# First-block rebalancing: FFN weight-split slots moved later, and part of the attention normalisation shared between VectorE and GpSimd

A Trainium2 kernel in raw Bass, reviewed for correctness before it was run.

## The reference

~~~python
import numpy as np
import jax
import jax.numpy as jnp
def _softmax(x, axis=-1):
    return jax.nn.softmax(x, axis=axis)
def _gelu(x):
    return jax.nn.gelu(x, approximate=True)
def _silu(x):
    return jax.nn.silu(x)
def _sigmoid(x):
    return jax.nn.sigmoid(x)
def _layernorm(x, axis=-1, eps=1e-05):
    m = jnp.mean(x, axis=axis, keepdims=True)
    v = jnp.var(x, axis=axis, keepdims=True)
    return (x - m) / jnp.sqrt(v + eps)
def _scatter_add(tgt, idx, src, axis=0):
    return tgt.at[idx].add(src)
def _segment_sum(src, seg, n):
    return jax.ops.segment_sum(src, seg, n)
kernel_name = 'mk_lm_tower_d1_tok_ids2048_r4_0e961c'
def setup_inputs(seed: int=0):
    np.random.seed(seed)
    _w = jnp.asarray
    def _rec_inputs():
        import jax
        import jax.numpy as jnp
        _rk = jax.random.key(seed)
        x = jax.random.randint(jax.random.fold_in(_rk, 1), (2, 1024), 0, 128, jnp.int32)
        return x
    x = _rec_inputs()
    def _L0_tok_setup():
        import jax, jax.numpy as jnp
        import numpy as np
        VOCAB = 128
        D_VIS = 512
        D_TXT = 512
        EPS = 1e-06
        VOCAB_OFFSET = 0
        def rms_norm(x, weight, eps):
            xf = x.astype(jnp.float32)
            var = jnp.mean(xf * xf, axis=-1, keepdims=True)
            normed = xf * jax.lax.rsqrt(var + eps)
            if weight is not None:
                normed = normed * weight.astype(jnp.float32)
            return normed.astype(x.dtype)
        key = jax.random.key(seed)
        k_ids, k_emb, k_w, k_proj = jax.random.split(key, 4)
        input_ids = jax.random.randint(k_ids, (8, 1024), 0, VOCAB, dtype=jnp.int64)
        emb_table = jax.random.normal(k_emb, (VOCAB, D_VIS), dtype=jnp.float32) * 0.02
        norm_weight = jnp.ones((D_VIS,), dtype=jnp.float32) + 0.01 * jax.random.normal(k_w, (D_VIS,), dtype=jnp.float32)
        proj_weight = jax.random.normal(k_proj, (D_TXT, D_VIS), dtype=jnp.float32) * 0.02
        return {'input_ids': input_ids, 'emb_table': emb_table, 'norm_weight': norm_weight, 'proj_weight': proj_weight}
    _L0_tok_all = _L0_tok_setup()
    _L0_tok_in = {k: v for k, v in _L0_tok_all.items() if k in ('emb_table', 'norm_weight', 'proj_weight')}
    del _L0_tok_all
    def _L0_attn_setup():
        import math
        import jax, jax.numpy as jnp
        import numpy as np
        B, T, D = (2, 512, 512)
        NH, NKV = (32, 8)
        HD = D // NH
        key = jax.random.key(seed)
        kx, kq, kk, kv, ko = jax.random.split(key, 5)
        s = 1.0 / math.sqrt(D)
        return {'x': jax.random.normal(kx, (B, T, D), dtype=jnp.float32), 'wq': jax.random.normal(kq, (D, NH * HD), dtype=jnp.float32) * s, 'wk': jax.random.normal(kk, (D, NKV * HD), dtype=jnp.float32) * s, 'wv': jax.random.normal(kv, (D, NKV * HD), dtype=jnp.float32) * s, 'wo': jax.random.normal(ko, (NH * HD, D), dtype=jnp.float32) * s}
    _L0_attn_all = _L0_attn_setup()
    _L0_attn_in = {k: v for k, v in _L0_attn_all.items() if k in ('wq', 'wk', 'wv', 'wo')}
    del _L0_attn_all
    def _L0_ffn_setup():
        import jax, jax.numpy as jnp
        import numpy as np
        DIM_IN = 512
        DIM_HIDDEN = 2048
        key = jax.random.key(seed)
        k_x, k_g, k_u, k_d = jax.random.split(key, 4)
        s_in = 1.0 / np.sqrt(DIM_IN)
        s_hid = 1.0 / np.sqrt(DIM_HIDDEN)
        x = jax.random.normal(k_x, (4, 512, DIM_IN), dtype=jnp.float32)
        w_gate = jax.random.uniform(k_g, (DIM_HIDDEN, DIM_IN), jnp.float32, -s_in, s_in)
        w_up = jax.random.uniform(k_u, (DIM_HIDDEN, DIM_IN), jnp.float32, -s_in, s_in)
        w_down = jax.random.uniform(k_d, (DIM_IN, DIM_HIDDEN), jnp.float32, -s_hid, s_hid)
        return {'x': x, 'w_gate': w_gate, 'w_up': w_up, 'w_down': w_down}
    _L0_ffn_all = _L0_ffn_setup()
    _L0_ffn_in = {k: v for k, v in _L0_ffn_all.items() if k in ('w_gate', 'w_up', 'w_down')}
    del _L0_ffn_all
    return {'x': x, 'L0_tok_emb_table': _L0_tok_in['emb_table'], 'L0_tok_norm_weight': _L0_tok_in['norm_weight'], 'L0_tok_proj_weight': _L0_tok_in['proj_weight'], 'L0_attn_wq': _L0_attn_in['wq'], 'L0_attn_wk': _L0_attn_in['wk'], 'L0_attn_wv': _L0_attn_in['wv'], 'L0_attn_wo': _L0_attn_in['wo'], 'L0_ffn_w_gate': _L0_ffn_in['w_gate'], 'L0_ffn_w_up': _L0_ffn_in['w_up'], 'L0_ffn_w_down': _L0_ffn_in['w_down']}
def reference(x, L0_tok_emb_table, L0_tok_norm_weight, L0_tok_proj_weight, L0_attn_wq, L0_attn_wk, L0_attn_wv, L0_attn_wo, L0_ffn_w_gate, L0_ffn_w_up, L0_ffn_w_down):
    import jax
    import jax.numpy as jnp
    def _L0_tok_ref(input_ids, emb_table, norm_weight, proj_weight):
        import jax, jax.numpy as jnp
        import numpy as np
        VOCAB = 128
        D_VIS = 512
        D_TXT = 512
        EPS = 1e-06
        VOCAB_OFFSET = 0
        def rms_norm(x, weight, eps):
            xf = x.astype(jnp.float32)
            var = jnp.mean(xf * xf, axis=-1, keepdims=True)
            normed = xf * jax.lax.rsqrt(var + eps)
            if weight is not None:
                normed = normed * weight.astype(jnp.float32)
            return normed.astype(x.dtype)
        hard_emb = emb_table[input_ids - VOCAB_OFFSET]
        hard_emb_norm = rms_norm(hard_emb, norm_weight, EPS)
        proj = jnp.einsum('bsd,ed->bse', hard_emb_norm, proj_weight)
        return rms_norm(proj, None, EPS)
    def _L0_attn_ref(x, wq, wk, wv, wo):
        import math
        import jax, jax.numpy as jnp
        import numpy as np
        B, T, D = (2, 512, 512)
        NH, NKV = (32, 8)
        HD = D // NH
        bsz, seqlen, _ = x.shape
        q = (x @ wq).reshape(bsz, seqlen, NH, HD).transpose(0, 2, 1, 3)
        k = (x @ wk).reshape(bsz, seqlen, NKV, HD).transpose(0, 2, 1, 3)
        v = (x @ wv).reshape(bsz, seqlen, NKV, HD).transpose(0, 2, 1, 3)
        rep = NH // NKV
        k = jnp.repeat(k, rep, axis=1)
        v = jnp.repeat(v, rep, axis=1)
        att = jnp.einsum('bhqd,bhkd->bhqk', q.astype(jnp.float32), k.astype(jnp.float32)) / math.sqrt(HD)
        mask = jnp.triu(jnp.ones((seqlen, seqlen), dtype=bool), k=1)
        att = jnp.where(mask[None, None, :, :], -jnp.inf, att)
        att = jax.nn.softmax(att, axis=-1)
        y = jnp.einsum('bhqk,bhkd->bhqd', att, v.astype(jnp.float32)).astype(q.dtype)
        y = y.transpose(0, 2, 1, 3).reshape(bsz, seqlen, NH * HD)
        return y @ wo
    def _L0_ffn_ref(x, w_gate, w_up, w_down):
        import jax, jax.numpy as jnp
        import numpy as np
        DIM_IN = 512
        DIM_HIDDEN = 2048
        gate = jnp.einsum('bsd,hd->bsh', x, w_gate)
        up = jnp.einsum('bsd,hd->bsh', x, w_up)
        gated = jax.nn.silu(gate) * up
        return jnp.einsum('bsh,dh->bsd', gated, w_down)
    h = _L0_tok_ref(x, L0_tok_emb_table, L0_tok_norm_weight, L0_tok_proj_weight)
    h = h + _L0_attn_ref(_layernorm(h, axis=-1), L0_attn_wq, L0_attn_wk, L0_attn_wv, L0_attn_wo)
    h = h + _L0_ffn_ref(_layernorm(h, axis=-1), L0_ffn_w_gate, L0_ffn_w_up, L0_ffn_w_down)
    return h
_drawn_inputs = setup_inputs
def setup_inputs(seed=0):
    import zlib
    import numpy as np
    out = dict(_drawn_inputs(seed))
    spreads = {}
    factors = {}
    for name, (base, spread) in spreads.items():
        noise = np.random.default_rng([zlib.crc32(name.encode()), seed]).standard_normal(out[name].shape)
        drawn = base * np.exp(spread * noise) if base else spread * noise
        out[name] = jnp.asarray(drawn.astype(out[name].dtype))
    for name, factor in factors.items():
        out[name] = (out[name] * factor).astype(out[name].dtype)
    return out
~~~

## The kernel before

This version passed the check below.

Parts that the change does not touch are left out, as marked.

~~~python
import concourse.bass as bass
from concourse import mybir
from contextlib import ExitStack
ALU = mybir.AluOpType
ACT = mybir.ActivationFunctionType
AX = mybir.AxisListType
F32 = mybir.dt.float32
F16 = mybir.dt.float16
BF16 = mybir.dt.bfloat16
I32 = mybir.dt.int32
U32 = mybir.dt.uint32
ABSMAX = bass.bass_isa.ReduceOp.max
P = 128
B, SEQ, VOCAB, D = 2, 1024, 128, 512
HEADS, KV, HD = 32, 8, 16
HID = 2048
TOK = B * SEQ
DC = D // P
HC = HID // P
TILES = TOK // P
BLK = 256
TPB = BLK // P
BLOCKS = TOK // BLK
REP = HEADS // KV
UPT = KV
UPB = UPT * TPB
GW = REP * P
PVW = 2 * HD + 1
SLOTS = HC + 4 * TPB
CH = 1024
NCH = 24
SHIFT = 3 * CH
STK = 64
MROW = 48
RING = 3
POOL_HALVES = (6, 8, 10, 12, 14)
EPS_RMS, EPS_LN = 1e-6, 1e-5
NEG = -3.0e38
X_UP = 2.0 ** 11
C_UP = 32.0
ONE_K = 2.0 ** 14
SEEN_MAX = 1.5
TINY = 1e-30
FIRST_SLOTS = dict(yt=(13, 20), wo=(15, 21), ln=(16, 21), xhat=(16, 21), xn=(18, 22), fetch=(17, 22), m=(23, 3))
LATER_SLOTS = dict(yt=(13, 20), wo=(14, 21), ln=(15, 21), xhat=(16, 21), xn=(18, 23), fetch=(18, 22), m=(22, 3))
HI_FIRST = {16: 0, 17: 1, 19: 2, 20: 3, 21: 4, 22: 5}
LOW_FIRST = {18: (0,), 20: (1, 2), 21: (3,), 23: (4,)}
HI_NEXT = {-1: 5, 0: 6, 1: 7, 3: 8, 4: 9, 6: 10, 7: 11, 9: 12, 10: 13, 12: 14, 13: 15, 14: 16, 15: 17, 16: 18, 17: 19, 18: 20,
           19: 21, 20: 22, 21: 23}
FILL = {0: 4, 1: 3, **{s: 2 for s in range(2, 17)}, 17: 4, 18: 4, 19: 4, 20: 4, 21: 6, 22: 6}
GROUP_SLOTS = range(4, 12)
GRAM = {s: (6 * (s - 6), min(64, 6 * (s - 5))) for s in range(6, 17)}
DN_BOUND_SLOT, DN_RED_SLOT, DN_SCALE_SLOT = 18, 20, 3
RSQRT_MAGIC = float(0x5F3759DF - (1 << 22) - (1 << 31))
NEWTON = 3
def lm_block(nc, x_col, embT, emb, nw, projT, wqkv, wo, ffn_w, out, tok_tab, l_tab0, l_tab1, g_tab0, g_tab1):
    ctx = ExitStack()
    with ctx:
        def sb(name, width, dt):
            return ctx.enter_context(nc.sbuf_tensor(name, [P, width], dt))
        def sem(name):
            return ctx.enter_context(nc.semaphore(name))
        wbuf = sb("ffn_weights", 2 * NCH * CH + SHIFT, F16)
        gated = sb("gated_split", 2 * HC * BLK, F16)
        gth, gtl = (gated[:, i * HC * BLK:(i + 1) * HC * BLK].rearrange("p (j n) -> p j n", j=HC) for i in (0, 1))
        Wo = sb("wo_split", 2 * DC * D, F16)
        Woh, Wol = (Wo[:, i * DC * D:(i + 1) * DC * D].rearrange("p (c n) -> p c n", c=DC) for i in (0, 1))
        act = sb("xnT_and_h1", 2 * 4096 + 4 * 1024, F16)
        xTh, xTl = ([act[:, b * 2048 + i * 1024:b * 2048 + (i + 1) * 1024].rearrange("p (c n) -> p c n", c=DC)
                     for b in (0, 1)] for i in (0, 1))
        h1 = [act[:, 4096 + i * 1024:4096 + (i + 1) * 1024].bitcast(F32) for i in range(4)]
        QG = [sb(f"token_rows{i}", 3072, F16) for i in range(TPB)]
        h0g = [QG[k][:, 2048:3072].bitcast(F32) for k in range(TPB)]
        Qst = sb("q_stack", RING * 256, F16)
        E = [sb(f"weights{i}", GW, F32) for i in range(RING)]
        WT = sb("weights_split", 2 * RING * GW, F16)
        WTh, WTl = ([WT[:, (2 * r + i) * GW:(2 * r + i + 1) * GW] for r in range(RING)] for i in (0, 1))
        cT = sb("counts_T", TOK, F16)
        KstA = sb("k_stack_even", KV * P, F16)
        KstB = sb("k_stack_odd", KV * P, F16)
        Va = sb("v_hi_lo_one", KV * PVW, F16)
        Va3 = Va[:, :].rearrange("p (g c) -> p g c", g=KV)
        ident = sb("ident", P, F32)
        id16 = sb("ident16", P, F16)
        PVs = [sb(f"pv{i}", HEADS * PVW, F32) for i in range(TPB)]
        y = sb("y", D, F32)
        yT = sb("yT_split", 2 * D, F16)
        xn = sb("xn", D, F32)
        agth = sb("gate_work", 6 * BLK, F32)
        ag, g2, th = ([agth[:, (2 * i + j) * BLK:(2 * i + j + 1) * BLK] for j in (0, 1)] for i in (0, 1, 2))
        mL, mG = ([sb(f"max_{n}{i}", HEADS, F32) for i in range(TPB)] for n in ("local", "group"))
        rden = [sb(f"rden{i}", HEADS, F32) for i in range(TPB)]
        st = sb("ln_stats", 40, F32)
        sc = sb("scales", 64, F32)
        pm = sb("part_max", 64, F32)
        idx = sb("indices", 3 * TILES, I32)
        idx_x, idx_l, idx_g = (idx[:, i * TILES:(i + 1) * TILES] for i in range(3))
        def raw(i):
            return wbuf[:, 2 * i * CH + SHIFT:2 * (i + 1) * CH + SHIFT].bitcast(F32)
        def raw_pair(i):
            return wbuf[:, 4 * i * CH + SHIFT:4 * (i + 1) * CH + SHIFT].bitcast(F32)
        def half(i, h):
            return wbuf[:, i * 2 * CH + h * CH:i * 2 * CH + (h + 1) * CH]
        def gu_w(j, up, c, h):
            return half(j, h)[:, up * 512 + c * P:up * 512 + (c + 1) * P]
        def dn_w(j, h):
            return half(16 + j // 2, h)[:, (j % 2) * D:(j % 2 + 1) * D]
        outs = [wbuf[:, NCH * 2 * CH + i * 1024:NCH * 2 * CH + (i + 1) * 1024].bitcast(F32) for i in range(2)]
        g32 = gated[:, :].bitcast(F32)
        t_proj = g32[:, 0:2048].rearrange("p (k n) -> p k n", k=DC)
        t_projc = g32[:, 2048:4096].rearrange("p (k n) -> p k n", k=DC)
        L0 = g32[:, 0:4096]
        a32 = act[:, :].bitcast(F32)
        t_w = a32[:, 0:3072].rearrange("p (k n) -> p k n", k=DC)
        L1 = a32[:, 0:4096]
        t_wo = raw_pair(11)
        gpre = yT[:, :].bitcast(F32)
        e_emb, e_embT, e_pcT = (E[i][:, :] for i in range(3))
        t_eT = e_embT.rearrange("p (k u) -> p k u", k=DC)
        t_pcT = e_pcT.rearrange("p (k u) -> p k u", k=DC)
        t_row = WT[:, 0:3072]
        t_q = WT[:, 0:2048]
        t_h0 = WT[:, 2048:3072].bitcast(F32)
        t_QT = agth[:, 0:1024].bitcast(F16)
        t_on = raw(20).bitcast(F16)
        t_seen = raw(21).bitcast(F16)
        QGf = QG[1][:, :]
        t_tri = QGf[:, 0:640]
        t_onesrow = QGf[:, 512:640]
        t_kst = QGf[:, 640:1152]
        t_kb = QGf[:, 1152:3072]
        q0f = QG[0][:, :].bitcast(F32)
        t_iota_r = q0f[:, 0:128]
        t_cmp = q0f[:, 128:384]
        t_junk = raw_pair(9).bitcast(F16)
        t_sq = raw_pair(8).bitcast(F16)
# ... lines 137 to 155 left out
        ps = ctx.enter_context(nc.psum_tensor("banks", [P, 8 * 512], F32))
# ... lines 157 to 191 left out
        POWQ, POWV, POWWO, POWG, POWD = 40, 42, 43, 44, 47
# ... lines 193 to 230 left out
            sp.wait_ge(tab["wo_lo"], 1)
            load_pair(11)
            write_groups(1)
            for t in range(TILES):
                sp.wait_ge(fin_rdy, t + 1)
                sp.dma_start(out[t * P:(t + 1) * P, :], outs[t % 2]).then_inc(stored[t % 2], 16)
            for k in range(TPB):
                sp.wait_ge(stored[k], 16 * BLOCKS)
        @block.gpsimd
        def _(pool):
            g = nc.gpsimd
            g.iota(t_iota_r, [[1, P]], base=0, channel_multiplier=0, allow_small_or_imprecise_dtypes=True)
            g.iota(t_u256, [[1, 1]], base=0, channel_multiplier=1, allow_small_or_imprecise_dtypes=True).then_inc(consts, 1)
            g.memset(t_tri, 1.0)
            g.memset(ident[:, :], 0.0)
            g.memset(id16[:, :], 0.0).then_inc(consts, 1)
            g.memset(t_one1, 1.0).then_inc(consts, 1)
            pool.wait_ge(consts, 3)
            g.affine_select(out=t_tri[:, 0:512], in_=t_tri[:, 0:512], compare_op=ALU.is_ge, fill=0.0, base=0,
                            pattern=[[1, 512]], channel_multiplier=-1).then_inc(consts, 1)
            g.affine_select(out=id16[:, :], in_=id16[:, :], compare_op=ALU.not_equal, fill=1.0, base=0,
                            pattern=[[-1, P]], channel_multiplier=1).then_inc(consts, 1)
            g.affine_select(out=ident[:, :], in_=ident[:, :], compare_op=ALU.not_equal, fill=1.0, base=0,
                            pattern=[[-1, P]], channel_multiplier=1).then_inc(consts, 1)
            g.memset(t_q, 0.0).then_inc(tab["zeroed"], 1)
            g.memset(t_kst, 0.0)
            kst = t_kst.rearrange("p (g c) -> p g c", g=KV)
            g.memset(Va3[:, :, 2 * HD:PVW], 1.0).then_inc(tab["zeroed"], 1)
            pool.wait_ge(tab["zeroed"], 2)
            g.memset(kst[:, :, MROW:MROW + 2], ONE_K).then_inc(tab["zeroed"], 1)
            for kk in (KstA[:, :], KstB[:, :], *KbA):
                g.memset(kk, 0.0)
            for kk in KbB:
                last = g.memset(kk, 0.0)
            last.then_inc(tab["zeroed"], 1)
            pool.wait_ge(tab["bounds"], 3)
            g.partition_all_reduce(pm[:, 36:40], pm[:, 32:36], P, ABSMAX).then_inc(tab["reduced"], 1)
            def fetch_rows(t):
                k = t % TPB
                if t >= TPB:
                    pool.wait_ge(h1_rdy, t - TPB + 1)
                g.indirect_dma_start(out=QG[k][:, :].bitcast(F32), out_offset=None, in_=tok_tab,
                                     in_offset=bass.IndirectOffsetOnAxis(ap=idx_x[:, t:t + 1].bitcast(U32), axis=0)
                                     ).then_inc(rows_in[k], 16)
            def fetch_max(t):
                k = t % TPB
                if t >= TPB:
                    pool.wait_ge(m_rdy, t - TPB + 1)
                g.indirect_dma_start(out=mL[k][:, :], out_offset=None, in_=(l_tab0, l_tab1)[t * P // SEQ],
                                     in_offset=bass.IndirectOffsetOnAxis(ap=idx_l[:, t:t + 1].bitcast(U32), axis=0)
                                     ).then_inc(mL_in[k], 16)
                g.indirect_dma_start(out=mG[k][:, :], out_offset=None, in_=(g_tab0, g_tab1)[t * P // SEQ],
                                     in_offset=bass.IndirectOffsetOnAxis(ap=idx_g[:, t:t + 1].bitcast(U32), axis=0)
                                     ).then_inc(mG_in[k], 16)
            pool.wait_ge(tab["gu_max"], 1)
            g.partition_all_reduce(pm[:, 44:46], pm[:, 40:42], P, ABSMAX).then_inc(tab["gu_red"], 1)
            pool.wait_ge(tok_out, 16)
            pool.wait_ge(tab["index"], 1)
            fetch_rows(0)
            for i in range(4):
                pool.wait_ge(l_out[0][i], 16)
            pool.wait_ge(g_out[0], 16)
            fetch_max(0)
            fetch_max(1)
            pool.wait_ge(tab["s_tab"], 2)
            fetch_rows(1)
            def split_high(i):
                pool.wait_ge(ffn_in[i // 2], 16)
                if i == 16:
                    pool.wait_ge(tab["dn_scaled"], 1)
                pool.wait_ge(split_lo, i - 1)
                g.tensor_scalar(half(i, 0)[:, 512:1024], raw(i)[:, 512:1024], s_u if i < 16 else s_d, None,
                                ALU.mult).then_inc(split_hi_up, 1)
            def phase(n, att, ffn, m):
                at = FIRST_SLOTS if n == 0 else LATER_SLOTS
                for s in range(SLOTS):
                    if ffn and 1 <= s <= HC:
                        j = s - 1
                        i = m * HC + j
                        pool.wait_ge(gt_hi, i + 1)
                        g.tensor_tensor(gtl[:, j, :], g2[j % 2], gth[:, j, :], ALU.subtract).then_inc(gt_lo, 1)
                    if att and 1 <= s <= UPB:
                        V = n * UPB + s - 1
                        pool.wait_ge(wt_hi, V + 1)
                        g.tensor_tensor(WTl[V % RING], E[V % RING][:, :], WTh[V % RING], ALU.subtract).then_inc(wt_lo, 1)
                    if att and n > 0 and 5 <= s < UPB + 5 and s % 2 == 1:
                        k, i = divmod((s - 5) // 2, 4)
                        t = n * TPB + k
                        pool.wait_ge(pv_ev, 4 * t + i + 1)
                        pool.wait_ge(yt_rdy, t)
                        w = 2 * REP * PVW
                        pv = PVs[k][:, i * w:(i + 1) * w].rearrange("p (h c) -> p h c", c=PVW)
                        yv = y[:, i * P:(i + 1) * P].rearrange("p (h d) -> p h d", d=HD)
                        g.tensor_tensor(yv, pv[:, :, 0:HD], pv[:, :, HD:2 * HD], ALU.add).then_inc(num_rdy, 1)
                        pool.wait_ge(num_rdy, 4 * t + i + 1)
                        pool.wait_ge(rd_rdy, 4 * t + i + 1)
                        last = g.tensor_tensor(yv, yv, rden[k][:, 8 * i:8 * i + 8].unsqueeze(2).broadcast_to([P, 8, HD]), ALU.mult)
                        if i == 3:
                            last.then_inc(y_rdy, 1)
                    for k in range(TPB):
                        t = n * TPB + k
                        if att and s == at["fetch"][k] and t + TPB < TILES:
                            if t + TPB == TILES // B:
                                pool.wait_ge(g_out[1], 16)
                                for i in range(4):
                                    pool.wait_ge(l_out[1][i], 16)
                            fetch_rows(t + TPB)
                            fetch_max(t + TPB)
                    if n == 1:
                        if HI_NEXT.get(s) in POOL_HALVES:
                            split_high(HI_NEXT[s])
                    if n == 0 and s == DN_RED_SLOT:
                        pool.wait_ge(tab["dn_max"], 1)
                        g.partition_all_reduce(pm[:, 51:52], pm[:, 50:51], P, ABSMAX).then_inc(tab["dn_red"], 1)
            phase(0, True, False, 0)
            for n in range(1, BLOCKS):
                phase(n, True, True, n - 1)
            phase(BLOCKS, False, True, BLOCKS - 1)
        @block.scalar
        def _(actq):
            a = nc.scalar
            for k in range(DC):
                actq.wait_ge(proj_in[k], 16)
                a.activation(t_junk[:, 512 * k:512 * (k + 1)], t_proj[:, k, :], ACT.Copy, scale=-1.0 / D,
                             accum_out=t_pmean[:, k:k + 1]).then_inc(tab["pmean"], 1)
            actq.wait_ge(emb_in, 16)
            a.activation(t_junk[:, 2048:2560], e_emb, ACT.Square, accum_out=st[:, 0:1]).then_inc(tab["ssq"], 1)
            for i in range(4):
                actq.wait_ge(tab["counts"], i + 1)
                a.activation(cT[:, i * 512:(i + 1) * 512], bank[i], ACT.Copy, scale=C_UP).then_inc(tab["counts_ev"], 1)
                a.activation(t_seen[:, i * 512:(i + 1) * 512], bank[i], ACT.Sign,
                             accum_out=t_nseen[:, i:i + 1]).then_inc(tab["nseen"], 1)
            actq.wait_ge(w_in, 16)
            a.activation(t_junk[:, 2560:3072].rearrange("p (k n) -> p k n", k=DC), t_w[:, :, 128:256], ACT.Square,
                         accum_out=pm[:, 34:35]).then_inc(tab["bounds"], 1)
            actq.wait_ge(tab["pcT"], 1)
            a.activation(e_pcT, bank[5], ACT.Copy).then_inc(tab["pcT_ev"], 1)
            def squares(i):
                actq.wait_ge(ffn_in[i], 16)
                src = raw_pair(i).rearrange("p (c m n) -> p m c n", c=2, m=2)
                for m in range(2):
                    u = 2 * i + m
                    if u >= 2:
                        actq.wait_ge(tab["gu_sq"], u - 1)
                    a.activation(t_sq[:, (2 + u % 2) * CH:(3 + u % 2) * CH].rearrange("p (c n) -> p c n", c=2), src[:, m],
                                 ACT.Square, accum_out=pm[:, u:u + 1]).then_inc(tab["gu_sq"], 1)
            actq.wait_ge(wo_in, 16)
            a.activation(t_sq[:, 0:2 * CH], t_wo, ACT.Square, accum_out=pm[:, 35:36]).then_inc(tab["bounds"], 1)
            squares(0)
            kst = t_kst.rearrange("p (g c d) -> p g c d", g=KV, d=HD)
            actq.wait_ge(tab["kv"], 1)
            actq.wait_ge(tab["cols"], 1)
            actq.wait_ge(tab["zeroed"], 4)
            kv3 = bank[6][:, 0:256].rearrange("p (i g d) -> p i g d", i=2, d=HD)
            for c in (0, 2):
                a.activation(kst[:, :, c, :], kv3[:, 0], ACT.Copy, scale=r_k).then_inc(tab["kh"], 1)
            a.activation(Va3[:, :, 0:HD], kv3[:, 1], ACT.Copy, scale=r_v).then_inc(tab["vh"], 1)
            qt = t_q.rearrange("p (h c d) -> p h c d", h=HEADS, d=HD)
            actq.wait_ge(tab["qm"], 1)
            q3 = bank[7].rearrange("p (h d) -> p h d", d=HD)
            for c in (0, 1):
                a.activation(qt[:, :, c, :], q3, ACT.Copy, scale=r_q).then_inc(tab["qh"], 1)
            a.activation(t_h0, bank[4], ACT.Copy, scale=c_a).then_inc(tab["h0"], 1)
            squares(1)
            actq.wait_ge(tab["h0"], 1)
            actq.wait_ge(tab["qlow"], 1)
            a.dma_start(tok_tab, t_row.bitcast(F32)).then_inc(tok_out, 16)
            actq.wait_ge(tab["qT"], 1)
            a.activation(t_QT[:, 0:1024], bank16[6], ACT.Copy).then_inc(tab["qT_ev"], 1)
            actq.wait_ge(tab["scaled"], 1)
            a.activation(Wo[:, 0:DC * D], t_wo, ACT.Copy, scale=s_wo).then_inc(tab["wo_hi"], 1)
# ... lines 402 to 421 left out
            def phase(n, att, ffn, m):
                at = FIRST_SLOTS if n == 0 else LATER_SLOTS
                for s in range(SLOTS):
# ... lines 425 to 431 left out
                    if att and s < UPB:
                        V = n * UPB + s
# ... lines 434 to 441 left out
                    if att and 1 <= s <= UPB:
                        V = n * UPB + s - 1
# ... lines 444 to 446 left out
                        a.activation(WTh[V % RING], E[V % RING][:, :], ACT.Copy).then_inc(wt_hi, 1)
                    if att and 4 <= s < UPB + 4 and s % 2 == 0:
                        i = (s - 4) // 2
                        k, gp = divmod(i, 4)
                        actq.wait_ge(pv_rdy, n * UPB + 2 * i + 2)
                        t = n * TPB + k
                        if gp == 0 and t >= TPB:
# ... lines 454 to 456 left out
                    for k in range(TPB):
                        t = n * TPB + k
                        if att and s == at["yt"][k]:
                            actq.wait_ge(yt_rdy, t + 1)
                            if t > 0:
# ... lines 462 to 465 left out
                            a.activation(yT[:, 0:D], tail(t), ACT.Copy).then_inc(yt_hi, 1)
                        if att and s == at["xn"][k]:
                            actq.wait_ge(xt_rdy, t + 1)
                            if t == 0:
# ... lines 470 to 476 left out
                    if n == 0:
                        if s in HI_FIRST:
                            split_high(HI_FIRST[s])
                    if n == 1 and s in HI_NEXT:
                        split_high(HI_NEXT[s])
            phase(0, True, False, 0)
            for n in range(1, BLOCKS):
# ... lines 484 to 486 left out
        def _(dve):
# ... lines 488 to 611 left out
            def scan(b):
                L = (L0, L1)[b].rearrange("p (i j h) -> p i j h", i=16, j=8)
                S = ps[:, :].rearrange("p (h j i) -> p i j h", h=HEADS, j=8)
# ... lines 615 to 621 left out
            def group_step(j, b=1):
                G = gpre[:, b * 256:(b + 1) * 256].rearrange("p (j h) -> p j h", j=8)
                if j == 0:
                    v.memset(G[:, 0, :], NEG).then_inc(tab["gstep"], 1)
                else:
                    L = (L0, L1)[b].rearrange("p (i j h) -> p i j h", i=16, j=8)
# ... lines 628 to 646 left out
            def down_scale():
                dve.wait_ge(tab["dn_red"], 1)
                root_powers(POWD, 51, 1)
                v.tensor_scalar(s_d, sc[:, 60:61], 2.0 ** 14, None, ALU.mult)
                v.tensor_scalar(c_out, c_gu, pw(POWD), 2.0 ** -11, ALU.mult, ALU.mult).then_inc(tab["dn_scaled"], 1)
            scan(0)
            for j in range(8):
                group_step(j, 0)
            weight_bounds()
            scan(1)
            def split_low(i):
                dve.wait_ge(split_hi, i + 1)
                if i in POOL_HALVES:
                    dve.wait_ge(split_hi_up, POOL_HALVES.index(i) + 1)
                if i > 0:
                    dve.wait_ge(split_lo, i)
                if i < 16:
                    v.scalar_tensor_tensor(half(i, 1)[:, 0:512], raw(i)[:, 0:512], s_g, half(i, 0)[:, 0:512],
                                           ALU.mult, ALU.subtract)
                    v.scalar_tensor_tensor(half(i, 1)[:, 512:1024], raw(i)[:, 512:1024], s_u, half(i, 0)[:, 512:1024],
                                           ALU.mult, ALU.subtract).then_inc(split_lo, 1)
                else:
                    v.scalar_tensor_tensor(half(i, 1), raw(i), s_d, half(i, 0), ALU.mult, ALU.subtract).then_inc(split_lo, 1)
            def place_max(t):
                k = t % TPB
                u = 16 * (t // TPB + 1)
                dve.wait_ge(mL_in[k], u)
                dve.wait_ge(mG_in[k], u)
                v.tensor_tensor(mL[k][:, :], mL[k][:, :], mG[k][:, :], ALU.max).then_inc(mstep, 1)
                dve.wait_ge(mstep, 2 * t + 1)
                dve.wait_ge(rows_in[k], u)
                at = QG[k][:, 0:2048].rearrange("p (h a c) -> p a h c", a=2, c=STK)
                mm = mL[k][:, :].rearrange("p (a h) -> p a h", a=2)
                v.tensor_scalar(at[:, :, :, MROW], mm, -1.0 / ONE_K, None, ALU.mult).then_inc(mstep, 1)
                dve.wait_ge(mstep, 2 * t + 2)
                v.scalar_tensor_tensor(at[:, :, :, MROW + 1], mm, -1.0 / ONE_K, at[:, :, :, MROW], ALU.mult,
                                       ALU.subtract).then_inc(m_rdy, 1)
            def stack(V):
                dve.wait_ge(q_tr, V + 1)
                if V >= RING:
                    dve.wait_ge(scores, V - RING + 1)
                r = V % RING
                v.tensor_copy(Qst[:, r * 256:(r + 1) * 256], b_Q[:, 0:256]).then_inc(q_st, 1)
            def store_rows(t):
                k = t % TPB
                dve.wait_ge(dn_rdy, t + 1)
                if t >= TPB:
                    dve.wait_ge(stored[k], 16 * (t // TPB))
                v.scalar_tensor_tensor(outs[k], f_bank[1 + k], c_out, h1[t % 4], ALU.mult, ALU.add).then_inc(fin_rdy, 1)
            def phase(n, att, ffn, m):
                at = FIRST_SLOTS if n == 0 else LATER_SLOTS
                for s in range(SLOTS):
                    if n == 2 and s == 0:
                        store_rows(0)
                    if n >= 2 and s == 0:
                        store_rows(n * TPB - 3)
                    if att and s + 1 < UPB:
                        stack(n * UPB + s + 1)
                    if ffn and 1 <= s <= HC:
                        j = s - 1
                        i = m * HC + j
                        dve.wait_ge(th_rdy, i + 1)
                        v.scalar_tensor_tensor(ag[j % 2], th[j % 2], 1.0, f_bank[j % 3][:, 0:BLK], ALU.add,
                                               ALU.mult).then_inc(a_rdy, 1)
                        dve.wait_ge(a_rdy, i + 1)
                        if i > 1:
                            dve.wait_ge(gt_lo, i - 1)
                        v.scalar_tensor_tensor(g2[j % 2], f_bank[j % 3][:, BLK:2 * BLK], 2.0 ** -54, ag[j % 2],
                                               ALU.mult, ALU.mult).then_inc(g2_rdy, 1)
                    if att and s < UPB:
                        V = n * UPB + s
                        t = n * TPB + s // UPT
                        dve.wait_ge(exp_done, V + 1)
                        w = E[V % RING][:, :].rearrange("p (h n) -> p h n", h=REP)
                        v.scalar_tensor_tensor(w, w, SEEN_MAX, cT[:, t * P:(t + 1) * P].unsqueeze(1).broadcast_to([P, REP, P]),
                                               ALU.min, ALU.mult).then_inc(w_rdy, 1)
                    if att and 5 <= s < UPB + 5 and s % 2 == 1:
                        k, i = divmod((s - 5) // 2, 4)
                        t = n * TPB + k
                        dve.wait_ge(pv_ev, 4 * t + i + 1)
                        if t >= TPB:
                            dve.wait_ge(y_rdy, t - TPB + 1)
                        w = 2 * REP * PVW
                        v.reciprocal(rden[k][:, 8 * i:8 * i + 8], PVs[k][:, i * w:(i + 1) * w]
                                     .rearrange("p (h c) -> p h c", c=PVW)[:, :, 2 * HD]).then_inc(rd_rdy, 1)
                        if n == 0:
                            if t > 0:
                                dve.wait_ge(yt_rdy, t)
                            pv = PVs[k][:, i * w:(i + 1) * w].rearrange("p (h c) -> p h c", c=PVW)
                            yv = y[:, i * P:(i + 1) * P].rearrange("p (h d) -> p h d", d=HD)
                            v.tensor_tensor(yv, pv[:, :, 0:HD], pv[:, :, HD:2 * HD], ALU.add).then_inc(num_rdy, 1)
                            dve.wait_ge(num_rdy, 4 * t + i + 1)
                            dve.wait_ge(rd_rdy, 4 * t + i + 1)
                            last = v.tensor_tensor(yv, yv, rden[k][:, 8 * i:8 * i + 8].unsqueeze(2).broadcast_to([P, 8, HD]),
                                                   ALU.mult)
                            if i == 3:
                                last.then_inc(y_rdy, 1)
                    for k in range(TPB):
                        t = n * TPB + k
                        if att and s == at["yt"][k]:
                            dve.wait_ge(yt_hi, t + 1)
                            v.tensor_tensor(yT[:, D:2 * D], tail(t), yT[:, 0:D], ALU.subtract).then_inc(yt_lo, 1)
                        if att and s == at["ln"][k]:
                            dve.wait_ge(wo_rdy, t + 1)
                            if t == 0:
                                for i in range(4):
                                    dve.wait_ge(l_out[1][i], 16)
                            if t >= 4:
                                dve.wait_ge(fin_rdy, t - 3)
                            v.scalar_tensor_tensor(h1[t % 4], tail(t), c_vo, h0g[k], ALU.mult, ALU.add).then_inc(h1_rdy, 1)
                            dve.wait_ge(h1_rdy, t + 1)
                            link(v.bn_stats(st[:, 26:32], h1[t % 4]))
                            link(v.bn_aggr(st[:, 32:34], st[:, 26:32]))
                            link(v.tensor_scalar(st[:, 34:35], st[:, 33:34], 0.5, 0.5 * EPS_LN, ALU.mult, ALU.add))
                        if att and s == at["xhat"][k]:
                            rsqrt(st[:, 34:35], st[:, 35:36], st[:, 36:37])
                            if t > 0:
                                dve.wait_ge(xt_rdy, t)
                            v.tensor_scalar(xn[:, :], h1[t % 4], st[:, 32:33], st[:, 35:36], ALU.subtract,
                                            ALU.mult).then_inc(xn_rdy, 1)
                        if att and s == at["xn"][k]:
                            dve.wait_ge(xt_hi, t + 1)
                            v.scalar_tensor_tensor(xTl[n % 2][:, :, k * P:(k + 1) * P], tail(t).rearrange("p (c n) -> p c n", c=DC),
                                                   X_UP, xTh[n % 2][:, :, k * P:(k + 1) * P], ALU.mult, ALU.subtract).then_inc(xt_lo, 1)
                    if att and s == at["m"][0] and n + 1 < BLOCKS:
                        place_max((n + 1) * TPB)
                    if att and n > 0 and s == at["m"][1]:
                        place_max(n * TPB + 1)
                    if ffn and m > 0 and s == 20:
                        store_rows(m * TPB)
                    if att and s == 23 and n + 1 < BLOCKS:
                        stack((n + 1) * UPB)
                    if n == 0:
                        for i in LOW_FIRST.get(s, ()):
                            split_low(i)
                        if s in GROUP_SLOTS:
                            group_step(s - GROUP_SLOTS[0])
                    if n == 1 and s - 1 in HI_NEXT:
                        split_low(HI_NEXT[s - 1])
                    if n == 0 and s == 0:
                        place_max(1)
                    if n == 0 and s == DN_BOUND_SLOT:
                        down_bound()
                    if n == 1 and s == DN_SCALE_SLOT:
                        down_scale()
            place_max(0)
            stack(0)
            phase(0, True, False, 0)
            for n in range(1, BLOCKS):
                phase(n, True, True, n - 1)
            phase(BLOCKS, False, True, BLOCKS - 1)
            store_rows(TILES - 1)
        @block.tensor
        def _(pe):
            t = nc.tensor
            on = t_on.rearrange("p (t u) -> p t u", t=TILES)
            pe.wait_ge(consts, 4)
            pe.wait_ge(tab["onehot"], 1)
            per = SEQ // P
            for q in range(4):
                b, top = divmod(q, 2)
                for e in range(4 * (top + 1)):
                    src = on[:, b * per + e, :]
                    if e < 4 * top:
                        last = t.matmul(bank[q], src, t_tri[:, P:P + 512], start=e == 0, stop=False)
                    else:
                        n = (4 * (top + 1) - e) * P
                        last = t.matmul(bank[q][:, 512 - n:512], src, t_tri[:, 0:n], start=e == 0, stop=e == 4 * top + 3)
                last.then_inc(tab["counts"], 1)
            pe.wait_ge(tab["eT"], 1)
            for k in range(DC):
# ... lines 818 to 911 left out
            def values(V):
# ... lines 913 to 921 left out
                last.then_inc(pv_rdy, 1)
            def phase(n, att, ffn, m):
                at = FIRST_SLOTS if n == 0 else LATER_SLOTS
                for s in range(SLOTS):
                    if att and s < UPB:
                        score(n * UPB + s)
                    if att and s + 1 < UPB:
                        turn(n * UPB + s + 1)
                    if att and 3 <= s < UPB + 3:
                        values(n * UPB + s - 3)
                    for k in range(TPB):
                        tl = n * TPB + k
                        if att and s == at["yt"][k]:
                            pe.wait_ge(y_rdy, tl + 1)
                            if tl > 1:
# ... lines 937 to 939 left out
                            last.then_inc(yt_rdy, 1)
                        if att and s == at["wo"][k]:
                            pe.wait_ge(yt_lo, tl + 1)
                            if tl == 0:
# ... lines 944 to 949 left out
                            last.then_inc(wo_rdy, 1)
                        if att and s == at["xn"][k]:
                            pe.wait_ge(xn_rdy, tl + 1)
                            for c in range(DC):
                                last = t.transpose(tail(tl)[:, c * P:(c + 1) * P], xn[:, c * P:(c + 1) * P], ident[:, :])
                            last.then_inc(xt_rdy, 1)
                    if att and s == 23 and n + 1 < BLOCKS:
                        turn((n + 1) * UPB)
                    if n == 0:
                        for _ in range(FILL.get(s, 0)):
# ... lines 960 to 1024 left out
def kernel(**inputs):
# ... lines 1026 to 1048 left out
    for name, a in lay.items():
        a = np.ascontiguousarray(a)
        arrays[f"in_{name}"] = a
        args.append(nc.dram_tensor(f"in_{name}", a.shape, mybir.dt.from_np(a.dtype), kind="ExternalInput").ap())
    args.append(nc.dram_tensor("out_rows_dram", (TOK, D), F32, kind="ExternalOutput").ap())
    args.append(nc.dram_tensor("token_table", (VOCAB, 1536), F32).ap())
    for b in range(B):
        args.append(nc.dram_tensor(f"local_table{b}", (VOCAB * VOCAB, HEADS), F32).ap())
    for b in range(B):
        args.append(nc.dram_tensor(f"group_table{b}", (VOCAB * 8, HEADS), F32).ap())
# ... lines 1059 to 1062 left out
~~~

## The change

The first block has VectorE doing both the attention normalisation and the first FFN weight splits, while GpSimd has spare time near its end. The change spreads the high and low weight splits over later slots, pushing high 5 and low 4 into the next block. From slot 17 of the first block it also hands the numerator add and the multiply by the reciprocal to GpSimd, as every later block already does. VectorE keeps computing the reciprocals, and the same semaphores carry the handover.

~~~diff
--- before.py
+++ after.py
@@ -42,13 +42,14 @@
 SEEN_MAX = 1.5
 TINY = 1e-30
 FIRST_SLOTS = dict(yt=(13, 20), wo=(15, 21), ln=(16, 21), xhat=(16, 21), xn=(18, 22), fetch=(17, 22), m=(23, 3))
 LATER_SLOTS = dict(yt=(13, 20), wo=(14, 21), ln=(15, 21), xhat=(16, 21), xn=(18, 23), fetch=(18, 22), m=(22, 3))
-HI_FIRST = {16: 0, 17: 1, 19: 2, 20: 3, 21: 4, 22: 5}
-LOW_FIRST = {18: (0,), 20: (1, 2), 21: (3,), 23: (4,)}
-HI_NEXT = {-1: 5, 0: 6, 1: 7, 3: 8, 4: 9, 6: 10, 7: 11, 9: 12, 10: 13, 12: 14, 13: 15, 14: 16, 15: 17, 16: 18, 17: 19, 18: 20,
+HI_FIRST = {16: 0, 17: 1, 20: 2, 21: 3, 22: 4}
+LOW_FIRST = {20: (0, 1), 21: (2,), 23: (3,)}
+HI_NEXT = {-1: 4, 0: 5, 1: 6, 3: 7, 4: 8, 6: 9, 7: 10, 8: 11, 9: 12, 11: 13, 12: 14, 13: 15, 14: 16, 15: 17, 16: 18, 17: 19, 18: 20,
            19: 21, 20: 22, 21: 23}
 FILL = {0: 4, 1: 3, **{s: 2 for s in range(2, 17)}, 17: 4, 18: 4, 19: 4, 20: 4, 21: 6, 22: 6}
+Y_ON_POOL = 17
 GROUP_SLOTS = range(4, 12)
 GRAM = {s: (6 * (s - 6), min(64, 6 * (s - 5))) for s in range(6, 17)}
 DN_BOUND_SLOT, DN_RED_SLOT, DN_SCALE_SLOT = 18, 20, 3
 RSQRT_MAGIC = float(0x5F3759DF - (1 << 22) - (1 << 31))
@@ -312,9 +313,9 @@
                     if att and 1 <= s <= UPB:
                         V = n * UPB + s - 1
                         pool.wait_ge(wt_hi, V + 1)
                         g.tensor_tensor(WTl[V % RING], E[V % RING][:, :], WTh[V % RING], ALU.subtract).then_inc(wt_lo, 1)
-                    if att and n > 0 and 5 <= s < UPB + 5 and s % 2 == 1:
+                    if att and 5 <= s < UPB + 5 and s % 2 == 1 and (n > 0 or s >= Y_ON_POOL):
                         k, i = divmod((s - 5) // 2, 4)
                         t = n * TPB + k
                         pool.wait_ge(pv_ev, 4 * t + i + 1)
                         pool.wait_ge(yt_rdy, t)
@@ -728,9 +729,9 @@
                             dve.wait_ge(y_rdy, t - TPB + 1)
                         w = 2 * REP * PVW
                         v.reciprocal(rden[k][:, 8 * i:8 * i + 8], PVs[k][:, i * w:(i + 1) * w]
                                      .rearrange("p (h c) -> p h c", c=PVW)[:, :, 2 * HD]).then_inc(rd_rdy, 1)
-                        if n == 0:
+                        if n == 0 and s < Y_ON_POOL:
                             if t > 0:
                                 dve.wait_ge(yt_rdy, t)
                             pv = PVs[k][:, i * w:(i + 1) * w].rearrange("p (h c) -> p h c", c=PVW)
                             yv = y[:, i * P:(i + 1) * P].rearrange("p (h d) -> p h d", d=HD)
~~~

## The check

The check is the build for the chip, then a run in the instruction-level simulator with its race detector on. The run must end, and the outputs must be finite and agree with the reference within bounds. The ways it can end:

A. it passes
B. a data race: two accesses to the same memory (SBUF, PSUM or DRAM) that nothing orders, a PSUM bank conflict among them
C. a semaphore race: a wait that different increments can meet, or an increment or clear that is not ordered with a wait and can change what the wait sees
D. deadlock or hang: instructions wait on each other for ever, whether the build finds the cycle, the simulator stops, or the run times out
E. NaN or inf turns up in an output or on the way
F. wrong values: finite, but they differ from the reference by more than the check allows
G. a read of memory that was never written or still holds another tile's data, or an access out of bounds
H. the build refuses the kernel: no space, an operand or instruction that the hardware rules do not allow, or a check of the builder such as low-precision accumulation
I. the chip stops the program with an error

## The review, before the run

**What moves.** `UPB` is 16, so the y blocks run at s = 5, 7, …, 19. With `Y_ON_POOL = 17`, block 0 keeps six on VectorE (t=0 i=0..3; t=1 i=0,1 at s=13 and 15). Two go to GpSimd (t=1 i=2,3 at s=17 and 19). The two conditions are complementary, so `num_rdy` still gets eight increments.

**`num_rdy`, least trust.** VectorE at s=15 issues its add with `.then_inc(num_rdy, 1)` (increment 6), then `dve.wait_ge(num_rdy, 4 * t + i + 1)`, which is 6. GpSimd at s=17 issues increment 7. The wait for 6 has one meaning only if increment 7 comes after increment 6.

The waits ahead of GpSimd's add are:
- `wt_hi` ≥ 16 at s=16. That rests on ScalarE's copy of V=15 and so on `w_rdy` 16. VectorE issues that instruction at s=15 before its y block, so it does not cover increment 6.
- `pv_ev` ≥ 7, from ScalarE at s=16 after `pv_rdy` ≥ 14, that is `values(13)` on PE at s=16. Through `wo` at s=15 PE has waited `yt_lo` ≥ 1, which VectorE raises at the end of s=13. That covers increment 5 only.
- `yt_rdy` ≥ 1, which rests on `y_rdy` 1 from VectorE at s=11.

`rd_rdy` ≥ 7 would prove VectorE had reached s=17, but GpSimd waits for it after the add has already raised `num_rdy`. The s=17 fetch, with its `h1_rdy` wait, also comes after the y block. None of the shown waits covers VectorE's s=15 wait; the omitted ScalarE and PE lines would have to supply one.

So five VectorE increments plus GpSimd's one can meet VectorE's wait for 6, and its multiply may then read `y[:, P:2P]` before its own add is done. Timing probably favours VectorE, but a detector working on ordering sees an unordered increment. The old handover was safe: GpSimd's increment 9 in block 1 sits behind `w_rdy` of block 1, after VectorE's increment 8.

**`y_rdy`.** GpSimd's increment 2 follows `yt_rdy` 1, hence PE's wait for 1. VectorE's y writes for t=1 i=0,1 are covered for PE because GpSimd waits `rd_rdy` 8, raised by VectorE at s=19, before the final multiply. Safe.

**`y`, `rden`, `PVs`.** The two engines write disjoint 128-column parts of `y`. The write after PE's read of tile 0 is held by `yt_rdy` ≥ 1. `rden` is read after `rd_rdy`. Its reuse in block 1 waits `y_rdy`. The guard on `PVs` reuse is in omitted lines and is already used with GpSimd readers in later blocks.

**Split tables.** Highs 0–4 are in `HI_FIRST` and 5–23 in `HI_NEXT`, each once and in order. Lows 0–3 are in block 0; low 4 comes at block 1 s=0 through key -1. `half(i,0)` overlaps `raw(i-2)`, so a high needs `split_lo` ≥ i-1. High 2 at s=20 needs low 0 (s=20). High 3 at s=21 needs low 1 (s=20). High 4 at s=22 needs low 2 (s=21). In block 1, high 11 (s=8) needs low 9 (s=7), high 12 (s=9) needs low 10 (s=8), and high 13 (s=11) needs low 11 (s=9). `POOL_HALVES` stays in ascending order.

**Deadlock.** At s=20 VectorE waits `yt_hi` 2, then ScalarE, PE, `y_rdy` 2, GpSimd s=19 and VectorE s=19. ScalarE's split at s=20 comes after its yT copy, and VectorE's lows come after `yt_lo`. No cycle. Low 5 lands at s=1, low 13 at s=12, low 15 at s=14, each before its slot's use.

**Numerics and operands.** The same arithmetic is done with operand shapes GpSimd already uses in later blocks, in SBUF only.

Chances: A 19, B 5, C 69, D 3, E 0.5, F 2, G 0.5, H 0.5, I 0.5.

Forecast: C.

## The result

The version failed with a semaphore race.

~~~text
SemaphoreRace: Pool (I-228) increments semaphore 207:num_ready from 6 to 7 and is not ordered after DVE (I-3441)'s wait for it >= 6, which can be met by DVE (I-3439) (incremented it to 6) and also by this update: on hardware the wait may pass after either.
~~~

## The repair

A later version passed the same check. Against the failing version:

~~~diff
--- before.py
+++ after.py
@@ -43,18 +43,19 @@
 TINY = 1e-30
 FIRST_SLOTS = dict(yt=(13, 20), wo=(15, 21), ln=(16, 21), xhat=(16, 21), xn=(18, 22), fetch=(17, 22), m=(23, 3))
 LATER_SLOTS = dict(yt=(13, 20), wo=(14, 21), ln=(15, 21), xhat=(16, 21), xn=(18, 23), fetch=(18, 22), m=(22, 3))
 HI_FIRST = {16: 0, 17: 1, 20: 2, 21: 3, 22: 4}
 LOW_FIRST = {20: (0, 1), 21: (2,), 23: (3,)}
 HI_NEXT = {-1: 4, 0: 5, 1: 6, 3: 7, 4: 8, 6: 9, 7: 10, 8: 11, 9: 12, 11: 13, 12: 14, 13: 15, 14: 16, 15: 17, 16: 18, 17: 19, 18: 20,
            19: 21, 20: 22, 21: 23}
 FILL = {0: 4, 1: 3, **{s: 2 for s in range(2, 17)}, 17: 4, 18: 4, 19: 4, 20: 4, 21: 6, 22: 6}
 Y_ON_POOL = 17
+Y_ON_DVE = (Y_ON_POOL - 5) // 2
 GROUP_SLOTS = range(4, 12)
 GRAM = {s: (6 * (s - 6), min(64, 6 * (s - 5))) for s in range(6, 17)}
 DN_BOUND_SLOT, DN_RED_SLOT, DN_SCALE_SLOT = 18, 20, 3
 RSQRT_MAGIC = float(0x5F3759DF - (1 << 22) - (1 << 31))
 NEWTON = 3
 def lm_block(nc, x_col, embT, emb, nw, projT, wqkv, wo, ffn_w, out, tok_tab, l_tab0, l_tab1, g_tab0, g_tab1):
     ctx = ExitStack()
     with ctx:
         def sb(name, width, dt):
@@ -317,19 +318,19 @@
                     if att and 5 <= s < UPB + 5 and s % 2 == 1 and (n > 0 or s >= Y_ON_POOL):
                         k, i = divmod((s - 5) // 2, 4)
                         t = n * TPB + k
                         pool.wait_ge(pv_ev, 4 * t + i + 1)
                         pool.wait_ge(yt_rdy, t)
                         w = 2 * REP * PVW
                         pv = PVs[k][:, i * w:(i + 1) * w].rearrange("p (h c) -> p h c", c=PVW)
                         yv = y[:, i * P:(i + 1) * P].rearrange("p (h d) -> p h d", d=HD)
                         g.tensor_tensor(yv, pv[:, :, 0:HD], pv[:, :, HD:2 * HD], ALU.add).then_inc(num_rdy, 1)
-                        pool.wait_ge(num_rdy, 4 * t + i + 1)
+                        pool.wait_ge(num_rdy, 4 * t + i + 1 - Y_ON_DVE)
                         pool.wait_ge(rd_rdy, 4 * t + i + 1)
                         last = g.tensor_tensor(yv, yv, rden[k][:, 8 * i:8 * i + 8].unsqueeze(2).broadcast_to([P, 8, HD]), ALU.mult)
                         if i == 3:
                             last.then_inc(y_rdy, 1)
                     for k in range(TPB):
                         t = n * TPB + k
                         if att and s == at["fetch"][k] and t + TPB < TILES:
                             if t + TPB == TILES // B:
                                 pool.wait_ge(g_out[1], 16)
@@ -729,20 +730,19 @@
                             dve.wait_ge(y_rdy, t - TPB + 1)
                         w = 2 * REP * PVW
                         v.reciprocal(rden[k][:, 8 * i:8 * i + 8], PVs[k][:, i * w:(i + 1) * w]
                                      .rearrange("p (h c) -> p h c", c=PVW)[:, :, 2 * HD]).then_inc(rd_rdy, 1)
                         if n == 0 and s < Y_ON_POOL:
                             if t > 0:
                                 dve.wait_ge(yt_rdy, t)
                             pv = PVs[k][:, i * w:(i + 1) * w].rearrange("p (h c) -> p h c", c=PVW)
                             yv = y[:, i * P:(i + 1) * P].rearrange("p (h d) -> p h d", d=HD)
-                            v.tensor_tensor(yv, pv[:, :, 0:HD], pv[:, :, HD:2 * HD], ALU.add).then_inc(num_rdy, 1)
-                            dve.wait_ge(num_rdy, 4 * t + i + 1)
+                            link(v.tensor_tensor(yv, pv[:, :, 0:HD], pv[:, :, HD:2 * HD], ALU.add))
                             dve.wait_ge(rd_rdy, 4 * t + i + 1)
                             last = v.tensor_tensor(yv, yv, rden[k][:, 8 * i:8 * i + 8].unsqueeze(2).broadcast_to([P, 8, HD]),
                                                    ALU.mult)
                             if i == 3:
                                 last.then_inc(y_rdy, 1)
                     for k in range(TPB):
                         t = n * TPB + k
                         if att and s == at["yt"][k]:
                             dve.wait_ge(yt_hi, t + 1)
~~~

## Which parts matter

Each of these was run through the same check:

- only the part of the repair at lines 52 to 52 (from `GROUP_SLOTS = range(4, 12)`) of the failing version: failed with a semaphore race, as before
- only the part of the repair at lines 738 to 739 (from `v.tensor_tensor(yv, pv[:, :, 0:HD], pv[:, :, HD:2 * HD], ALU.add).then`) of the failing version: deadlocked ("DeadlockException: Deadlock detected! / simulate(): machine quiescent with 43 timeline(s) still parked — deadlock: /   core 0 I-104: parked on SemWait { wait: SyncWait { sync_type: semaphore, id: 225, ant_name: Some("out_ready"), wait_mode: sem_ge_imm, wait_value: Some(1), wait_reg: None }, receive_overhead_ns: 0 }")
- the repair without its part at lines 326 to 326 (from `pool.wait_ge(num_rdy, 4 * t + i + 1)`) of the failing version: deadlocked ("DeadlockException: Deadlock detected! / simulate(): machine quiescent with 43 timeline(s) still parked — deadlock: /   core 0 I-104: parked on SemWait { wait: SyncWait { sync_type: semaphore, id: 225, ant_name: Some("out_ready"), wait_mode: sem_ge_imm, wait_value: Some(1), wait_reg: None }, receive_overhead_ns: 0 }")
- the repair without its part at lines 738 to 739 (from `v.tensor_tensor(yv, pv[:, :, 0:HD], pv[:, :, HD:2 * HD], ALU.add).then`) of the failing version: failed with a semaphore race, as before

## Why

**The fault.** `num_rdy` is one counter, and in block 0 two engines now raise it.

With `UPB` = 16, the y blocks run at s = 5, 7, …, 19, eight in all. `if n == 0 and s < Y_ON_POOL:` leaves six on VectorE, which raise the counter to 1..6. GpSimd takes s = 17 and s = 19.

At s = 15 (k = 1, i = 1) VectorE issues its add with `.then_inc(num_rdy, 1)` and then `dve.wait_ge(num_rdy, 4 * t + i + 1)`. With t = 1 and i = 1 the wait value is 6. At s = 17 GpSimd issues its own add with `.then_inc(num_rdy, 1)`.

The wait for 6 means "VectorE's sixth add is done" only if GpSimd's increment comes after the increment of that add. The lines printed before GpSimd's add do not force this:
- `wt_hi` ≥ 16 leads back to `w_rdy`, which VectorE raises earlier in trip s = 15 than the y add.
- `pv_ev` ≥ 7 leads back through PE to `yt_lo` ≥ 1, raised at s = 13. That covers VectorE's wait for 5, not for 6.
- `yt_rdy` ≥ 1 concerns tile 0.

`pool.wait_ge(rd_rdy, 4 * t + i + 1)` would prove that VectorE had reached s = 17, but it stands after GpSimd's increment. Five VectorE increments plus one from GpSimd also make 6. The tool says exactly this: the Pool update from 6 to 7 "is not ordered after" VectorE's wait for 6, which "can be met by DVE (I-3439) (incremented it to 6) and also by this update".

Before the change the handover fell between blocks. In block 1 GpSimd waits for `wt_hi` 17, and so, through a ScalarE wait that must stand in left-out lines, for VectorE's `w_rdy` 17, which VectorE issues after all of block 0. That version passed.

**The repair.** VectorE's add is now `link(v.tensor_tensor(...))` with neither increment of nor wait on `num_rdy`, so GpSimd alone raises that counter. GpSimd's wait is lowered by `Y_ON_DVE` = (17 − 5) // 2 = 6. Its first wait is 4 + 2 + 1 − 6 = 1. In block 1, t = 2 with i = 0 gives 8 + 1 − 6 = 3, its third add.

The runs show that the two edits need each other:
- Without the VectorE lines (738 to 739) the race stays as before.
- Without the lowered wait (line 326) the kernel deadlocks. At s = 17 GpSimd's own add brings the counter to 1, and the next line waits for 7. All remaining increments are GpSimd's own later adds, which stand behind that wait. The one parked wait that is printed, on `out_ready`, is by its name a wait for the output, not this spot.
- The VectorE edit alone deadlocks in the same way.
- The `Y_ON_DVE` constant alone changes nothing. It only supplies the number.

This cures the race and does not merely silence the check: no foreign increment can meet a wait on `num_rdy` any more, and VectorE's add-to-multiply order is now left to `link`, with which the check passed. The moved split tables, `HI_FIRST`, `LOW_FIRST` and `HI_NEXT`, stay in the passing version and have nothing to do with the fault.

**Not settled.** The body of `link` is left out, so which semaphore it uses is not shown. Placing GpSimd's `rd_rdy` wait before its add should also order the increment, since VectorE's `rd_rdy` 7 comes after its wait for 6 (not run).

## On a chip

It could do harm: if GpSimd's increment landed while VectorE's sixth add was still in flight, VectorE's multiply could read unfinished columns of `y`, because the Trainium skill's page "VectorE: DVE Perf Modes" says that consecutive VectorE instructions do not make a read after a write safe without a semaphore. The code permits that order, but no run shows it, and GpSimd would have to finish its s = 17 add before VectorE's s = 15 add finished.

## The review in hindsight

The review was right, in letter and in place. It named VectorE's wait for 6 and GpSimd's increment 7, the same pair the tool reports.

The deciding step was to refuse the equal total as proof. It noted that "`num_rdy` still gets eight increments" and then asked what orders GpSimd's increment after VectorE's last wait. It traced each wait ahead of GpSimd's add back to the VectorE instruction it covers. `w_rdy` 16 falls before the y block of s = 15, and `yt_lo` 1 covers "increment 5 only". It also saw that the waits that would have helped, `rd_rdy` ≥ 7 and the `h1_rdy` wait of the s = 17 fetch, come after the increment, and why the old handover between blocks was safe.

It marked openly that left-out ScalarE and PE lines could have supplied an order; the result shows that they do not. Its clearing of the split tables agrees with the repair, which leaves them alone.

## What to carry to other kernels

When work that raises a shared counter is moved from one engine to another, a matching total of increments proves little. For the last wait of the old engine, find a wait ahead of the new engine's first increment that stands for the old engine's last increment or for something the old engine did after it. One way out is to let each engine raise a counter of its own, and then each wait value that counted the other engine's increments must be rebased: here the two edits done singly gave the old race or a deadlock.
